# A change to a kernel

A Trainium2 kernel in raw Bass. Each change is traced through the code before it is run; then its result is given, and at the end why.

## The inputs

From the reference program:

~~~python
kernel_name = 'mk_conv_attn_hybrid_d2_conv_nhwc512_r4_d98976'
~~~

The reference program's inputs, by name, type and shape:

~~~text
x: float32 [16, 32, 32, 128]
L0_conv_qkv_w: float32 [384, 128]
L0_conv_q_bias: float32 [128]
L0_conv_v_bias: float32 [128]
L0_conv_logit_scale: float32 [16, 1, 1]
L0_conv_cpb_w1: float32 [128, 2]
L0_conv_cpb_b1: float32 [128]
L0_conv_cpb_w2: float32 [16, 128]
L0_conv_proj_w: float32 [128, 128]
L0_conv_proj_b: float32 [128]
L0_conv_norm1_g: float32 [128]
L0_conv_norm1_b: float32 [128]
L0_conv_fc1_w: float32 [512, 128]
L0_conv_fc1_b: float32 [512]
L0_conv_fc2_w: float32 [128, 512]
L0_conv_fc2_b: float32 [128]
L0_conv_norm2_g: float32 [128]
L0_conv_norm2_b: float32 [128]
L1_attn_Wqkv: float32 [128, 384]
L1_attn_Wout: float32 [128, 128]
L1_attn_bout: float32 [128]
L1_attn_conv_w: float32 [33, 1, 2, 16]
L1_ffn_gate_w: float32 [8, 128]
L1_ffn_gate_b: float32 [8]
L1_ffn_sw1: float32 [2, 512, 128]
L1_ffn_sb1: float32 [2, 512]
L1_ffn_sw2: float32 [2, 128, 512]
L1_ffn_sb2: float32 [2, 128]
L1_ffn_rw1: float32 [8, 512, 128]
L1_ffn_rb1: float32 [8, 512]
L1_ffn_rw2: float32 [8, 128, 512]
L1_ffn_rb2: float32 [8, 128]
~~~

## The kernel

This version passes the check below. Parts that the changes do not touch are left out, as marked.

~~~python
from contextlib import ExitStack
import math
import numpy as np
import concourse.bass as bass
from concourse import mybir
F32 = mybir.dt.float32
F16 = mybir.dt.float16
ALU = mybir.AluOpType
ACT = mybir.ActivationFunctionType
X = mybir.AxisListType.X
C = 128
P = 128
HW = 32
WS, SS = 8, 4
N = WS * WS
T = HW * HW
NP = T // P
NH, HD = 16, 8
AH, AD = 8, 16
LM = 64
SEG = T // LM
F = 512
NE = 8
NX = 10
FC = F // P
# ... lines 26 to 28 left out
TG = 512
NR = 2 * 16 * T // TG + NE - 1
RJ = 33
class Signal:
    def __init__(self, sem, per, by=1):
        self.sem, self.per, self.by = sem, per, by
    def at(self, turn, n):
        return turn * (self.per * self.by) + n * self.by
# ... lines 37 to 66 left out
def build(nc, NB, A, out):
    _, _, _, KY, KX = window_constants()
    with ExitStack() as ctx:
        def sb(name, shape, dt=F32):
            return ctx.enter_context(nc.sbuf_tensor(name, shape, dt))
        phase_sems = []
        def sem(name):
            phase_sems.append(nc.alloc_semaphore(name))
            return phase_sems[-1]
# ... lines 76 to 79 left out
        def signal(name, per, by=1):
            return Signal(sem(name), per, by)
# ... lines 82 to 84 left out
        psum = ctx.enter_context(nc.psum_tensor("psum", [P, 8 * 512], F32))
        def apart(eng):
            eng.sem_inc(s_apart, 1)
        def banks(i, n):
            return psum[:, 512 * i:512 * (i + n)]
        def bank(i):
            return banks(i, 1)
        ident = sb("ident", [P, P])
# ... lines 93 to 99 left out
        wvc = sb("wvc", [P, C])
        wout = sb("wout", [P, C])
        gw = sb("gw", [P, NE])
        gb = sb("gb", [P, NE])
        headmask = sb("headmask", [P, AH])
        nhalf = sb("nhalf", [P, NP])
        ones1 = sb("ones1", [1, P])
        tri16 = sb("tri16", [P, P], F16)
        ones16 = sb("ones16", [P, P], F16)
# ... lines 109 to 117 left out
        def phase_setup(c1, W):
            with ExitStack() as c2:
                def sb(name, shape, dt=F32):
                    return c2.enter_context(nc.sbuf_tensor(name, shape, dt))
# ... lines 122 to 273 left out
        def phase_attention(c1, W):
            I32 = mybir.dt.int32
            BF16 = mybir.dt.bfloat16
            def sb(name, shape, dt=F32):
                return c1.enter_context(nc.sbuf_tensor(name, shape, dt))
# ... lines 279 to 288 left out
            mT = sb("mT", [P, 2, P], F16)
            pT = sb("pT", [P, 2, 4, 2, 2 * N])
            rs = sb("rs", [P, NH])
            on = sb("on", [P, 2, C])
            onT = sb("onT", [P, 2, P])
# ... lines 294 to 298 left out
            beside = psum[:, 0:4 * 512].rearrange("q (j c) -> q j c", j=4)
            heads, turned = beside[:, :, 0:256], beside[:, :, 256:512]
            maxima = bank(7)[:, 256:320].bitcast(F16)
# ... lines 302 to 320 left out
                def real(self):
                    return not isinstance(self.b, int) or 0 <= self.b < NB
# ... lines 323 to 328 left out
            def met(eng, s, q, n=1):
                if q.real():
                    eng.wait_ge(s.sem, (s.per * s.by) * NP * q.b + s.by * (s.per * q.p + n))
# ... lines 332 to 362 left out
            with nc.Block() as block:
# ... lines 364 to 540 left out
                def _(pe):
                    high = lambda a: a.bitcast(BF16).rearrange("p (n two) -> p n two", two=2)[:, :, 1]
                    def rows(j):
                        return slice(32 * j, 32 * j + 32)
# ... lines 545 to 659 left out
        def phase_mlp(W):
            TURNS = NB // 2
            assert NB % 2 == 0
            with ExitStack() as c1:
                def sb(name, shape, dt=F32):
                    return c1.enter_context(nc.sbuf_tensor(name, shape, dt))
# ... lines 666 to 676 left out
                tr_ps, hi_ok, lo_ok, ve_ok, rstd_ok, xb_ok = (
                    signal("f_" + k, 1) for k in "tr_ps hi_ok lo_ok ve_ok rstd_ok xb_ok".split())
                h_ps, gl_ok, o_ps, st_ok, mv_ok, g_ok, x_ok = (
                    signal("f_" + k, 4) for k in "h_ps gl_ok o_ps st_ok mv_ok g_ok x_ok".split())
                class Group:
# ... lines 682 to 684 left out
                    def real(self):
                        return not isinstance(self.g, int) or 0 <= self.g < TURNS
# ... lines 687 to 690 left out
                    def rows(self, dram):
                        return dram[self.g * 2 + self.k // 2].rearrange("(t p) c -> p t c", p=P)\
                            [:, 4 * (self.k % 2):4 * (self.k % 2) + 4, :]
                def met(eng, s, q, n=1):
                    if q.real():
                        eng.wait_ge(s.sem, (s.per * s.by * 4) * q.g + s.by * (s.per * q.k + n))
# ... lines 697 to 842 left out
        def phase_landmarks(lnT, klA, xA, xTA, yA, stR, stC):
            assert NB % 2 == 0
            TURNS = NB // 2
            with ExitStack() as c1:
                def sb(name, shape, dt=F32):
                    return c1.enter_context(nc.sbuf_tensor(name, shape, dt))
                t_in = sb("l_t", [P, NP, C])
# ... lines 850 to 852 left out
                lt = sb("l_lt", [P, T])
# ... lines 854 to 867 left out
                t_land = signal("l_t_land", 1, 16)
                st_ok, mv_ok, xn_ok = (signal("l_" + k, NP) for k in ("st_ok", "mv_ok", "xn_ok"))
                var_ok, rstd_ok, lnT_ok, kl_ps, s2_ps, d2_ok, e2_ok, m2_ok, x_ok, xT_ps, xT_ok, xkeep_ok = (
# ... lines 871 to 878 left out
                class Step:
# ... lines 880 to 883 left out
                    def real(self):
                        return not isinstance(self.g, int) or 0 <= self.g < TURNS
# ... lines 886 to 889 left out
                    def image(self):
                        return self.g * 2 + self.odd
                def met(eng, s, q, n=1):
                    if q.real():
                        eng.wait_ge(s.sem, (s.per * s.by * 8) * q.g + s.by * (s.per * q.k + n))
                def known(eng, s, q, n=1):
                    if q.real():
                        eng.wait_ge(s.sem, (s.per * s.by * 2) * q.g + s.by * (s.per * q.odd + n))
# ... lines 898 to 1133 left out
        def phase_pinv(xA, xTA, yA, zA, stR, stC):
            G = min(4, NB)
            with ExitStack() as c1:
                def sb(name, shape, dt=F32):
                    return c1.enter_context(nc.sbuf_tensor(name, shape, dt))
# ... lines 1139 to 1170 left out
                with nc.Block() as block:
# ... lines 1172 to 1252 left out
                    def _(pe):
# ... lines 1254 to 1259 left out
                        def group(g):
# ... lines 1261 to 1275 left out
                            for it in range(ITERS):
                                for k in range(3):
                                    for i in range(G):
                                        if it == 0 and k == 0:
                                            pe.wait_ge(a_ok.sem, a_ok.at(g, i + 1))
                                        pe.wait_ge(t_ok.sem, t_ok.at(g, G * (n - 1) + i + 1))
                                        apart(pe)
                                        if it == 0 and k == 2:
                                            pe.wait_ge(y_in.sem, y_in.at(g, i + 1))
# ... lines 1285 to 1292 left out
                            for i in range(G):
                                pe.wait_ge(a_ok.sem, a_ok.at(g, G * ITERS + i + 1))
                                pe.wait_ge(x_in.sem, x_in.at(g, i + 1))
                                apart(pe)
                                each(n, i, AD, lambda h, q: xs[half(q), i, LM * h:LM * h + LM],
# ... lines 1298 to 1303 stand in the diff
                def sb(name, shape, dt=F32):
                    return c1.enter_context(nc.sbuf_tensor(name, shape, dt))
                def two(name, shape):
# ... lines 1307 to 1318 stand in the diff
                onT = sb("m_onT", [P, 2, P])
                xn = sb("m_xn", [P, NP, C])
                rest = sb("m_rest", [P, NP, C])
                st = sb("m_st", [P, NP, 6])
                mv = sb("m_mv", [P, NP, 2])
                rstd = sb("m_rstd", [P, NP])
                xf = sb("m_xf", [P, T])
                xh = sb("m_xh", [P, T], F16)
                lg = sb("m_lg", [P, NP, NE])
                lm = sb("m_lm", [P, NP])
                gt = sb("m_gt", [P, NP, NE, NE])
# ... lines 1330 to 1337 stand in the diff
                mk16 = sb("m_mk16", [P, NP, NE], F16)
                pb = sb("m_pb", [P, NP, NE])
                prod = sb("m_prod", [P, 2, NP, NE])
                wprod = sb("m_wprod", [P, 2, NP, NE])
                posf = sb("m_posf", [P, 2, NP])
# ... lines 1343 to 1360 stand in the diff
                gate = signal("m_gate", 15)
                pos_ps, run_ok, idx_ok, hi16_ok, xtok_ok = (
# ... lines 1363 to 1371 stand in the diff
                        self.t = self.k % NP
                        self.odd = self.k // NP
                        self.r = self.k % 2
                    def real(self):
                        return not isinstance(self.g, int) or 0 <= self.g < TURNS
# ... lines 1377 to 1380 left out
                    def image(self):
                        return self.g * 2 + self.odd
                def met(eng, s, q):
                    if q.real():
                        eng.wait_ge(s.sem, (s.by * 16) * q.g + s.by * (q.k + 1))
                def known(eng, s, q, n=1):
                    if q.real():
                        eng.wait_ge(s.sem, (s.per * s.by * 2) * q.g + s.by * (s.per * q.odd + n))
                def tiles(eng, body):
# ... lines 1390 to 1392 left out
                        for g in range(2, TURNS - 1):
                            for k in range(16):
                                body(Tile(g, k))
                    for k in range(16):
# ... lines 1397 to 1403 stand in the diff
                    def _(sp):
                        for dst, name in LOADS:
                            sp.dma_start(dst[:], A[name]).then_inc(m_load, 16)
                        def step(j):
                            x, w = j + NP, j - 2 * NP
# ... lines 1409 to 1420 stand in the diff
                        tiles(sp, step)
# ... lines 1422 to 1427 stand in the diff
                            n += 1
                        for k in range(2):
                            for half in range(2):
                                gp.wait_ge(zd_set, n)
                                gp.memset(zd[k][64 * half:64 * half + 64, :, half, AD:AD + 1], 1.0).then_inc(zd_set, 1)
# ... lines 1433 to 1442 stand in the diff
                                met(gp, w_ps, j - 2)
                                old = w - NP
                                if old.real():
                                    gp.wait_ge(sent[old.odd].sem, sent[old.odd].at(old.g + 1, 0))
                                    apart(gp)
                                for k in range(2):
                                    q = slice(64 * k, 64 * k + 64)
                                    if k:
                                        known(gp, zd_in, x, 1)
# ... lines 1452 to 1465 stand in the diff
                                if old.real():
                                    gp.wait_ge(sent[y.odd].sem, sent[y.odd].at(old.g + 1, 0))
                                apart(gp)
# ... lines 1469 to 1472 left out
                            if j.t == 5 and y.real():
                                known(gp, hi_ok, y, 2)
                                gp.tensor_copy(x16[:, y.image(), 0:T], xh[:]).then_inc(keep_ok.sem, 1)
# ... lines 1476 to 1487 left out
                        for k in range(2):
                            gp.wait_ge(sent[k].sem, sent[k].at(TURNS, 0))
                    @block.scalar
# ... lines 1491 to 1514 stand in the diff
                                ac.activation(lt[x.odd][:], lnT[:, x.image(), :], ACT.Copy).then_inc(lt_in.sem, 1)
                            if j.t == 2 and x.real():
                                for u in range(2):
                                    known(ac, qT_ps, x, u + 1)
                                    ac.activation(qT[x.odd][:, 512 * u:512 * u + 512], bank((1, 7)[u]), ACT.Copy)\
                                        .then_inc(qT_ok.sem, 1)
                            if j.t == 3 and y.real():
# ... lines 1522 to 1524 left out
                                for u in range(2):
                                    known(ac, xf_ps, y, u + 1)
                                    s = slice(512 * u, 512 * u + 512)
                                    ac.activation(xf[:, s], bank((1, 7)[u]), ACT.Copy).then_inc(xf_ok.sem, 1)
                                    ac.activation(xh[:, s], bank((1, 7)[u]), ACT.Copy).then_inc(hi_ok.sem, 1)
                            if j.t == 5 and y.real():
                                known(ac, gate, y, 3)
                                ac.activation(lg[:], lg[:], ACT.Exp).then_inc(ex_ok.sem, 1)
                        tiles(ac, step)
# ... lines 1534 to 1549 stand in the diff
                            o = bank(6)[:, 0:AH * (AD + 1)].rearrange("p (h d) -> p h d", h=AH)
                            ve.reciprocal(r1[:, q.r, :], o[:, :, AD]).then_inc(r_ok.sem, 1)
                            met(ve, r_ok, q)
                            ve.tensor_tensor(on[:, q.r, :].rearrange("p (h d) -> p h d", h=AH), o[:, :, 0:AD],
                                             r1[:, q.r, :].unsqueeze(2).to_broadcast([P, AH, AD]), ALU.mult)\
# ... lines 1555 to 1561 stand in the diff
                            ve.bn_stats(st[:, q.t, :], t2[q.odd][:, q.t, :]).then_inc(st_ok.sem, 1)
                        def gate_logits(y):
                            known(ve, lg_ps, y)
                            ve.tensor_tensor(lg[:], bank(1)[:, 0:NP * NE].rearrange("p (t e) -> p t e", e=NE),
                                             gb[:].unsqueeze(1).to_broadcast([P, NP, NE]), ALU.add).then_inc(gate.sem, 1)
                            known(ve, gate, y, 1)
                            ve.tensor_reduce(lm[:], lg[:], X, ALU.max).then_inc(gate.sem, 1)
                            known(ve, gate, y, 2)
                            ve.tensor_tensor(lg[:], lg[:], lm[:].unsqueeze(2).to_broadcast([P, NP, NE]), ALU.subtract)\
                                .then_inc(gate.sem, 1)
                        def gate_compare(y):
                            known(ve, ex_ok, y)
                            ve.tensor_reduce(lm[:], lg[:], X, ALU.add).then_inc(gate.sem, 1)
                            known(ve, gate, y, 4)
                            ve.reciprocal(lm[:], lm[:]).then_inc(gate.sem, 1)
                            known(ve, gate, y, 5)
# ... lines 1578 to 1590 stand in the diff
                                             tri[:].rearrange("p a b -> p (a b)").unsqueeze(1).to_broadcast([P, NP, NE * NE]),
                                             ALU.mult).then_inc(gate.sem, 1)
                            known(ve, gate, y, 9)
                            flat = lambda a: a[:].rearrange("p t a b -> p (t a b)")
                            ve.tensor_tensor(flat(gt), flat(gt), flat(eq), ALU.add).then_inc(gate.sem, 1)
                            known(ve, gate, y, 10)
                            ve.tensor_reduce(rank[:].rearrange("p t e -> p (t e)"), gt[:].rearrange("p t a b -> p (t a) b"),
                                             X, ALU.add).then_inc(gate.sem, 1)
                            known(ve, gate, y, 11)
                            known(ve, run_ok, y - NP)
                            for k in range(2):
                                ve.tensor_scalar(sel[:, k], rank[:], float(k), None, ALU.is_equal).then_inc(gate.sem, 1)
                            ve.tensor_scalar(mk16[:], rank[:], 2.0, None, ALU.is_lt).then_inc(gate.sem, 1)
                            known(ve, gate, y, 14)
                            known(ve, cwT_ps, y - NP)
                            ve.tensor_tensor(cwl[:], mk16[:], lg[:], ALU.mult).then_inc(gate.sem, 1)
# ... lines 1607 to 1612 left out
                        def positions(w):
# ... lines 1614 to 1616 left out
                            ve.tensor_reduce(red[:], mk16[:].rearrange("p t e -> p e t"), X, ALU.add).then_inc(pos.sem, 1)
                            known(ve, pos, w, 1)
                            ve.tensor_tensor(prod[:].rearrange("p k t e -> p k (t e)"),
                                             sel[:].rearrange("p k t e -> p k (t e)"),
                                             pb[:].rearrange("p t e -> p (t e)").unsqueeze(1).to_broadcast([P, 2, NP * NE]),
                                             ALU.mult).then_inc(pos.sem, 1)
                            known(ve, pos, w, 2)
                            ve.tensor_tensor(run16[:], run16[:], red[:], ALU.add).then_inc(run_ok.sem, 1)
                            known(ve, pos, w, 3)
                            ve.tensor_reduce(posf[:].rearrange("p k t -> p (k t)"), prod[:].rearrange("p k t e -> p (k t) e"),
                                             X, ALU.add).then_inc(pos.sem, 1)
                            old = w - 2 * NP
                            if old.real():
                                ve.wait_ge(sent[w.odd].sem, sent[w.odd].at(old.g + 1, 0))
                            known(ve, pos, w, 4)
                            ve.tensor_copy(idxl[w.odd][:], posf[:]).then_inc(idx_ok.sem, 1)
                            ve.tensor_copy(posA[:, w.image(), :], posf[:].rearrange("p k t -> p (k t)")).then_inc(pos.sem, 1)
# ... lines 1634 to 1640 stand in the diff
                                for u in range(2):
# ... lines 1642 to 1654 stand in the diff
                                    ve.bn_aggr(mv[:, t, :], st[:, t, :]).then_inc(mv_ok.sem, 1)
# ... lines 1656 to 1663 stand in the diff
                                known(ve, xtok_ok, y - NP)
                                for t in range(NP):
                                    ve.tensor_scalar(xn[:, t, :], t2[y.odd][:, t, :], mv[:, t, 0:1], rstd[:, t:t + 1],
                                                     ALU.subtract, ALU.mult).then_inc(xn_ok.sem, 1)
                            if j.t == 5 and y.real():
# ... lines 1669 to 1671 left out
                                ve.tensor_tensor(x16[:, y.image(), T:2 * T], xf[:], xh[:], ALU.subtract).then_inc(lo_ok.sem, 1)
                            if j.t == 6 and y.real():
                                gate_compare(y)
                            if j.t == 7 and y.real():
                                gate_choose(y)
                        tiles(ve, step)
# ... lines 1678 to 1701 stand in the diff
                                pe.transpose(bank(0)[:, 0:P], on[:, q.r, :], ident[:]).then_inc(onT_ps.sem, 1)
                            if j.t == 0 and w.real():
                                known(pe, gate, w, 15)
                                known(pe, hi_ok, w, 2)
# ... lines 1706 to 1708 left out
                                i.then_inc(cwT_ps.sem, 1)
                            def normed_first(u):
                                known(pe, qT_ok, x, u + 1)
                                known(pe, b_ok, w, 2)
                                for t in range(4 * u, 4 * u + 4):
                                    known(pe, xn_ok, y, t + 1)
                                    i = pe.transpose(bank((1, 7)[u])[:, (t % 4) * P:(t % 4 + 1) * P], xn[:, t, :], ident[:])
# ... lines 1716 to 1723 stand in the diff
                                else:
                                    pe.wait_ge(run_set, 1)
                                at = bank(6)[:, 256:256 + NP * NE]
                                pe.matmul(at, tri16[:], mk16[:].rearrange("p t e -> p (t e)"), start=True, stop=False,
                                          skip_group_check=True)
                                for d in range(1, NP):
                                    pe.matmul(at[:, d * NE:NP * NE], ones16[:], mk16[:, 0:NP - d].rearrange("p t e -> p (t e)"),
                                              start=False, stop=False, skip_group_check=True)
# ... lines 1732 to 1753 stand in the diff
                                    i = pe.matmul(bank((1, 7)[t // 4])[:, (t % 4) * C:(t % 4 + 1) * C], cwT[:, t * P:(t + 1) * P],
                                                  b2r[:], start=True, stop=True)
                                i.then_inc(b_ps.sem, 1)
                            if j.t == 2 and x.real():
# ... lines 1758 to 1772 left out
        def phase_experts(lnT, posA, wts):
            NRC = NR * FC
            NQ = 2 * NB
            NC = NRC + NQ * 2 * FC
            with ExitStack() as c1:
                def sb(name, shape, dt=F32):
                    return c1.enter_context(nc.sbuf_tensor(name, shape, dt))
# ... lines 1780 to 1810 left out
                h_ps, g_ok, hi_a, hi_v, lo_ok, y_ps = (sem("e_" + k) for k in "h_ps g_ok hi_a hi_v lo_ok y_ps".split())
# ... lines 1812 to 1831 left out
                with nc.Block() as block:
                    @block.sync
                    def _(sp):
# ... lines 1835 to 1839 left out
                        for e in range(NE):
                            at = sp.value_load(pad[0:1, e:e + 1], min_val=0, max_val=NE * RJ * TG)
# ... lines 1842 to 1891 left out
                    def _(ac):
                        ac.wait_ge(tab_ok, 2)
                        for c in range(NC):
                            e, f = place(c)
                            if routed(c) and f == 0:
                                own = ac.value_load(tab[0:1, 0, c // FC:c // FC + 1], min_val=0, max_val=NX - 1)
# ... lines 1898 to 1909 left out
                    def _(ve):
# ... lines 1911 to 1945 left out
                        def packed(e):
                            pos = posA[:].rearrange("p b i -> p (b i)")
# ... lines 1948 to 1978 left out
                        for c in range(NC):
# ... lines 1980 to 1996 left out
                            else:
                                q, at = (c - NRC) // (2 * FC), (c - NRC) % (2 * FC)
# ... lines 1999 to 2008 left out
                    def _(pe):
# ... lines 2010 to 2021 left out
                        own = {}
# ... lines 2023 to 2042 left out
                        def output(c):
# ... lines 2044 to 2054 left out
                            for t in range(4):
                                o = bank(4 + n % 2)[:, C * t:C * t + C]
                                g = slice(t * P, t * P + P)
                                pe.matmul(o, ghi[:, c % 4, g], w2hi[:, e, f, :], start=first and t == 0, stop=False,
                                          skip_group_check=True)
                                pe.matmul(o, ghi[:, c % 4, g], w2lo[:, e, f, :], start=False, stop=False,
                                          skip_group_check=True)
                                i = pe.matmul(o, glo[:, c % 4, g], w2hi[:, e, f, :], start=False, stop=True,
                                              skip_group_check=True)
# ... lines 2064 to 2079 left out
        klA = sb("klA", [P, NB, LM])
        zA = sb("zA", [P, NB, 4 * AD])
        with ExitStack() as c2:
            def sb2(name, shape):
                return c2.enter_context(nc.sbuf_tensor(name, shape, F32))
# ... lines 2085 to 2097 left out
def host_arrays(inp):
    rel, queries, keys, _, _ = window_constants()
    f = lambda a: np.ascontiguousarray(a)
    rows = lambda a, *s: f(np.broadcast_to(np.reshape(a, (1, *s)), (P, *s)))
    I = {k: np.asarray(v) for k, v in inp.items()}
# ... lines 2103 to 2107 left out
    hh, cc = np.meshgrid(np.arange(AH), np.arange(AD), indexing="ij")
    hh, cc = hh.reshape(-1), cc.reshape(-1)
    convT = kernel_w[hh[None, :] - hh[:, None] + 16, cc[None, :] % 2, cc[:, None]]
    convmask = (cc[None, :] // 2 == cc[:, None] // 2).astype(np.float32)
# ... lines 2112 to 2117 stand in the diff
    for k in range(2):
        e = p // 32 + 4 * k
        esel[p, k, e] = 1.0
        rid16[:, k] = e + 2
# ... lines 2122 to 2127 left out
    return {
        "x": f(I["x"]).reshape(-1, T, C),
        "ident": np.eye(P, dtype=np.float32), "ident16": np.eye(P, dtype=np.float16),
        "tri16": np.triu(np.ones((P, P), np.float16), 1), "ones16": np.ones((P, P), np.float16),
# ... lines 2132 to 2138 stand in the diff
        "wqkT": f(L0("qkv_w").T), "qb": rows(np.concatenate([L0("q_bias"), np.zeros_like(L0("q_bias"))]), 2 * C),
        "projT": f(L0("proj_w").T), "projb": rows(L0("proj_b"), C),
        "vbcol": f(np.broadcast_to(L0("v_bias")[:, None], (C, P))),
        "g1": rows(L0("norm1_g"), C), "be1": rows(L0("norm1_b"), C),
# ... lines 2143 to 2149 left out
def kernel(**inputs):
# ... lines 2151 to 2156 left out
    NB = arrays["in_x"].shape[0]
# ... lines 2158 to 2161 left out
~~~

## The check

Each version is built for the chip and then run in the instruction-level simulator with its race detector on. The run must end, and the outputs must be finite and agree with the reference within bounds. A version can fail by a data race, a semaphore race, a deadlock, NaN or inf, wrong values, a read of memory that it has not written, or a refusal by the build. The simulator fills memory that was never written with NaN and refuses most reads of bytes that still belong to an earlier tile.

## Change 1, to the kernel above

~~~diff
--- before.py
+++ after.py
@@ -1298,6 +1298,7 @@
                                      lambda h, q: ay[half(q), i, h, LM:LM + AD], stride=AD)
                         groups(pe, group)
         def phase_mix(lnT, klA, zA, posA, wts):
+            BF16 = mybir.dt.bfloat16
             assert NB % 2 == 0
             TURNS = NB // 2
             with ExitStack() as c1:
@@ -1307,12 +1308,18 @@
                     return [sb(f"{name}{k}", shape) for k in range(2)]
                 t_in = two("m_t", [P, NP, C])
                 lt = two("m_lt", [P, T])
-                klm = two("m_klm", [P, AH, LM])
+                kl2 = two("m_kl2", [P, 2, LM])
                 zd = two("m_zd", [P, 4, 2, AD + 1])
                 qT = two("m_qT", [P, T])
                 t2 = two("m_t2", [P, NP, C])
-                m1 = sb("m_m1", [P, 2, AH])
-                e1 = sb("m_e1", [P, 2, AH, LM])
+                mq = sb("m_mq", [P, 2, P], BF16)
+                mT = sb("m_mT", [P, 2, P], BF16)
+                minus = sb("m_minus", [P, P])
+                minus16 = sb("m_minus16", [P, P], BF16)
+                ident_b = sb("m_ident", [P, P], BF16)
+                hm2 = sb("m_hm2", [P, 2])
+                bo2 = sb("m_bo2", [64, C], F16)
+                bo16 = sb("m_bo16", [64, C], F16)
                 p1T = sb("m_p1T", [P, 2, 4, P])
                 r1 = sb("m_r1", [P, 2, AH])
                 on = sb("m_on", [P, 2, C])
@@ -1330,8 +1337,7 @@
                 eq = sb("m_eq", [P, NP, NE, NE])
                 tri = sb("m_tri", [P, NE, NE])
                 bout = sb("m_bout", [P, C])
-                b2r = sb("m_b2r", [NE, C])
-                b2s = sb("m_b2s", [P, 2, C])
+                b2r = sb("m_b2r", [NE + 2, C])
                 rank = sb("m_rank", [P, NP, NE])
                 cwl = sb("m_cwl", [P, NP, NE])
                 sel = sb("m_sel", [P, 2, NP, NE])
@@ -1343,18 +1349,19 @@
                 red = sb("m_red", [P, NE])
                 idxl = [sb(f"m_idxl{k}", [P, 2, NP], mybir.dt.int32) for k in range(2)]
                 xt16 = [sb(f"m_xt16{k}", [P, NP, 2, C], F16) for k in range(2)]
-                cwT = sb("m_cwT", [NE, T])
+                cwT = sb("m_cwT", [NE + 2, T])
                 x16 = lnT[:].bitcast(F16)
                 m_load = sem("m_load")
-                b2s_ok = sem("m_b2s_ok")
+                made = sem("m_made")
+                bo_ok = sem("m_bo_ok")
                 zd_set = sem("m_zd_set")
                 run_set = sem("m_run_set")
                 wp_ok = signal("m_wp_ok", 1)
                 t_land = signal("m_t_land", 1, 16)
                 stored = signal("m_stored", 1, 16)
-                lt_in, klm_ok, tb_ok, var_ok, rstd_ok, keep_ok, lo_ok, lg_ps, ex_ok, cwT_ps, b_ps, r_out = (
-                    signal("m_" + k, 1) for k in "lt_in klm_ok tb_ok var_ok rstd_ok keep_ok lo_ok lg_ps ex_ok cwT_ps b_ps "
-                                                 "r_out".split())
+                lt_in, klm_ok, var_ok, rstd_ok, keep_ok, lo_ok, lg_ps, ex_ok, cwT_ps, b_ps = (
+                    signal("m_" + k, 1) for k in "lt_in klm_ok var_ok rstd_ok keep_ok lo_ok lg_ps ex_ok cwT_ps "
+                                                 "b_ps".split())
                 zd_in, qT_ps, qT_ok, xf_ps, xf_ok, hi_ok, cwT_ok, b_ok = (
                     signal("m_" + k, 2) for k in "zd_in qT_ps qT_ok xf_ps xf_ok hi_ok cwT_ok b_ok".split())
                 mv_ok, xn_ok = signal("m_mv_ok", NP), signal("m_xn_ok", NP)
@@ -1363,9 +1370,13 @@
                     signal("m_" + k, 1) for k in "pos_ps run_ok idx_ok hi16_ok xtok_ok".split())
                 pos = signal("m_pos", 5)
                 sent = [signal(f"m_sent{k}", 2 * NP, 16) for k in range(2)]
-                s_ps, mx_ok, d_ok, e_ok, eT_ps, eT_ok, o_ps, r_ok, on_ok, onT_ps, onT_ok, w_ps, t2_ok, st_ok = (
-                    signal("m_" + k, 1) for k in "s_ps mx_ok d_ok e_ok eT_ps eT_ok o_ps r_ok on_ok onT_ps onT_ok w_ps t2_ok "
+                s_ps, mx_ok, mT_ps, mT_ok, t_ps, pr_ok, o_ps, r_ok, on_ok, onT_ps, onT_ok, w_ps, t2_ok, st_ok = (
+                    signal("m_" + k, 1) for k in "s_ps mx_ok mT_ps mT_ok t_ps pr_ok o_ps r_ok on_ok onT_ps onT_ok w_ps t2_ok "
                                                  "st_ok".split())
+                beside = psum[:, 2 * 512:6 * 512].rearrange("p (j c) -> p j c", j=4)
+                heads = [beside[:, :, P * k:P * k + P] for k in range(2)]
+                turned = beside[:, :, 2 * P:3 * P]
+                maxima = bank(6)[:, 384:448].bitcast(BF16)
                 class Tile:
                     def __init__(self, g, k):
                         self.g, self.k = (g + k // 16 if k // 16 or isinstance(g, int) else g), k % 16
@@ -1397,7 +1408,7 @@
                         body(Tile(TURNS - 1, k))
                     for k in range(2 * NP):
                         body(Tile(TURNS, k))
-                LOADS = ((tri, "tri"), (bout, "bout"), (b2r, "b2r"), (b2s, "b2s"), (tri16, "tri16"),
+                LOADS = ((tri, "tri"), (bout, "bout"), (b2r, "b2r"), (minus, "minus"), (tri16, "tri16"),
                          (ebase, "ebase"), (rconst, "rconst"), (rid16, "rid16"))
                 with nc.Block() as block:
                     @block.sync
@@ -1409,12 +1420,10 @@
                             if j.t == 1 and x.real():
                                 met(sp, t2_ok, j - 2)
                                 apart(sp)
-                                known(sp, tb_ok, x - NP)
-                                apart(sp)
                                 sp.dma_start(t_in[x.odd][:], mid[x.image()].rearrange("(t p) c -> p t c", p=P))\
                                     .then_inc(t_land.sem, 16)
                             if j.t == 2 and w.real():
-                                known(sp, r_out, w)
+                                known(sp, b_ok, w, 2)
                                 apart(sp)
                                 sp.dma_start(res[w.image()].rearrange("(t p) c -> p t c", p=P), rest[:])\
                                     .then_inc(stored.sem, 16)
@@ -1422,6 +1431,9 @@
                         sp.wait_ge(stored.sem, stored.at(NB, 0))
                     @block.gpsimd
                     def _(gp):
+                        gp.memset(mq[:].rearrange("p r c -> p (r c)"), 0.0).then_inc(made, 1)
+                        gp.memset(cwT[:], 1.0).then_inc(made, 1)
+                        gp.memset(bo2[:], 0.0).then_inc(made, 1)
                         n = 0
                         for k in range(2):
                             gp.memset(zd[k][:], 0.0).then_inc(zd_set, 1)
@@ -1433,10 +1445,9 @@
                                 n += 1
                         gp.wait_ge(zd_set, n)
                         gp.wait_ge(m_load, 16 * len(LOADS))
-                        gp.wait_ge(b2s_ok, 1)
                         def step(j):
                             x, y, w = j + NP, j - NP, j - 2 * NP
-                            if j.t == 0 and y.real():
+                            if j.t == 1 and y.real():
                                 known(gp, var_ok, y)
                                 gp.tensor_tensor(rstd[:], rstd[:], nhalf[:, 0:NP], ALU.pow).then_inc(rstd_ok.sem, 1)
                             if j.t == 1 and x.real():
@@ -1452,14 +1463,6 @@
                                     gp.tensor_copy(zd[x.odd][q, :, k, 0:AD],
                                                    zA[q, x.image(), :].rearrange("p (h d) -> p h d", h=4)).then_inc(zd_in.sem, 1)
                                 known(gp, zd_in, x, 2)
-                            if j.t == 2 and w.real():
-                                known(gp, b_ok, w, 2)
-                                gp.tensor_tensor(rest[:], rest[:], b2s[:, 0, :].unsqueeze(1).to_broadcast([P, NP, C]), ALU.add)\
-                                    .then_inc(r_out.sem, 1)
-                            if j.t == 3 and x.real():
-                                known(gp, t_land, x)
-                                gp.tensor_tensor(t_in[x.odd][:], t_in[x.odd][:], bout[:].unsqueeze(1).to_broadcast([P, NP, C]),
-                                                 ALU.add).then_inc(tb_ok.sem, 1)
                             if j.t == 3 and y.real():
                                 known(gp, xn_ok, y, NP)
                                 old = y - 2 * NP
@@ -1491,24 +1494,25 @@
                     def _(ac):
                         def step(j):
                             x, y, w = j + NP, j - NP, j - 2 * NP
-                            if j.real():
-                                met(ac, eT_ps, j)
-                                met(ac, o_ps, j - 2)
-                                ac.activation(p1T[:, j.r].rearrange("p a c -> p (a c)"), bank(4 + j.r), ACT.Copy)\
-                                    .then_inc(eT_ok.sem, 1)
-                            q = j - 1
+                            q = j - 2
                             if q.real():
                                 met(ac, onT_ps, q)
                                 met(ac, w_ps, q - 2)
                                 ac.activation(onT[:, q.r, :], bank(0)[:, 0:P], ACT.Copy).then_inc(onT_ok.sem, 1)
+                            if j.real():
+                                met(ac, t_ps, j)
+                                met(ac, o_ps, j - 2)
+                                ac.activation(p1T[:, j.r], turned, ACT.Exp).then_inc(pr_ok.sem, 1)
                             q = j + 1
                             if q.real():
-                                met(ac, d_ok, q)
-                                ac.activation(e1[:, q.r], e1[:, q.r], ACT.Exp).then_inc(e_ok.sem, 1)
+                                met(ac, mT_ps, q)
+                                met(ac, t_ps, q - 2)
+                                ac.activation(mT[:, q.r, :], maxima, ACT.Copy).then_inc(mT_ok.sem, 1)
                             if j.t == 0 and w.real():
                                 known(ac, cwT_ps, w)
+                                ac.wait_ge(made, 2)
                                 for u in range(2):
-                                    ac.activation(cwT[:, 512 * u:512 * u + 512], bank((1, 7)[u])[0:NE, :], ACT.Copy)\
+                                    ac.activation(cwT[0:NE, 512 * u:512 * u + 512], bank((1, 7)[u])[0:NE, :], ACT.Copy)\
                                         .then_inc(cwT_ok.sem, 1)
                             if j.t == 1 and x.real():
                                 met(ac, w_ps, j - 2)
@@ -1534,16 +1538,21 @@
                     @block.vector
                     def _(ve):
                         ve.wait_ge(m_load, 16 * len(LOADS))
-                        ve.tensor_tensor(b2s[:, 0, :], b2s[:, 0, :], b2s[:, 1, :], ALU.add).then_inc(b2s_ok, 1)
+                        ve.tensor_copy(ident_b[:], ident[:]).then_inc(bo_ok, 1)
+                        ve.tensor_copy(minus16[:], minus[:]).then_inc(bo_ok, 1)
+                        ve.tensor_reduce(hm2[:], headmask[:].rearrange("p (j g) -> p g j", g=2), X, ALU.add).then_inc(bo_ok, 1)
+                        ve.tensor_copy(bo16[:], bout[0:64, :]).then_inc(bo_ok, 1)
+                        ve.wait_ge(made, 3)
+                        ve.tensor_copy(bo2[0:1, :], bout[0:1, :]).then_inc(bo_ok, 1)
+                        ve.wait_ge(bo_ok, 4)
+                        ve.tensor_tensor(bo2[32:33, :], bout[32:33, :], bo16[32:33, :], ALU.subtract).then_inc(bo_ok, 1)
+                        ve.wait_ge(bo_ok, 6)
                         ve.memset(run16[:], 0.0).then_inc(run_set, 1)
-                        def soft(q):
+                        def top(q):
                             met(ve, s_ps, q)
-                            met(ve, eT_ps, q - 2)
-                            s = bank(2 + q.r).rearrange("p (h l) -> p h l", h=AH)
-                            ve.tensor_reduce(m1[:, q.r, :], s, X, ALU.max).then_inc(mx_ok.sem, 1)
-                            met(ve, mx_ok, q)
-                            ve.tensor_tensor(e1[:, q.r], s, m1[:, q.r, :].unsqueeze(2).to_broadcast([P, AH, LM]),
-                                             ALU.subtract).then_inc(d_ok.sem, 1)
+                            met(ve, mT_ps, q - 2)
+                            ve.tensor_reduce(mq[:, q.r, :].rearrange("p (j c) -> p j c", j=4)[:, :, 0:2],
+                                             heads[q.r].rearrange("p j (g l) -> p j g l", g=2), X, ALU.max).then_inc(mx_ok.sem, 1)
                         def normed(q):
                             met(ve, o_ps, q)
                             met(ve, onT_ps, q - 2)
@@ -1555,7 +1564,7 @@
                                 .then_inc(on_ok.sem, 1)
                         def add_out(q):
                             met(ve, w_ps, q)
-                            known(ve, tb_ok, q)
+                            known(ve, t_land, q)
                             ve.tensor_tensor(t2[q.odd][:, q.t, :], bank(0)[:, C:2 * C], t_in[q.odd][:, q.t, :], ALU.add)\
                                 .then_inc(t2_ok.sem, 1)
                             met(ve, t2_ok, q)
@@ -1578,13 +1587,10 @@
                             ve.tensor_tensor(lg[:], lg[:], lm[:].unsqueeze(2).to_broadcast([P, NP, NE]), ALU.mult)\
                                 .then_inc(gate.sem, 1)
                             known(ve, gate, y, 6)
-                            for t in range(NP):
-                                other = lg[:, t, :].unsqueeze(1).to_broadcast([P, NE, NE])
-                                own = lg[:, t, :].unsqueeze(2).to_broadcast([P, NE, NE])
-                                i1 = ve.tensor_tensor(eq[:, t], other, own, ALU.is_equal)
-                                i2 = ve.tensor_tensor(gt[:, t], other, own, ALU.is_gt)
-                            i1.then_inc(gate.sem, 1)
-                            i2.then_inc(gate.sem, 1)
+                            other = lg[:].unsqueeze(2).to_broadcast([P, NP, NE, NE])
+                            own = lg[:].unsqueeze(3).to_broadcast([P, NP, NE, NE])
+                            ve.tensor_tensor(eq[:], other, own, ALU.is_equal).then_inc(gate.sem, 1)
+                            ve.tensor_tensor(gt[:], other, own, ALU.is_gt).then_inc(gate.sem, 1)
                         def gate_choose(y):
                             known(ve, gate, y, 8)
                             ve.tensor_tensor(eq[:].rearrange("p t a b -> p t (a b)"), eq[:].rearrange("p t a b -> p t (a b)"),
@@ -1634,7 +1640,7 @@
                         def step(j):
                             x, y, w = j + NP, j - NP, j - 2 * NP
                             if (j + 1).real():
-                                soft(j + 1)
+                                top(j + 1)
                             if j.t == 1 and w.real():
                                 known(ve, b_ps, w)
                                 known(ve, stored, w - NP)
@@ -1642,13 +1648,13 @@
                                     ve.tensor_tensor(rest[:, 4 * u:4 * u + 4, :].rearrange("p t c -> p (t c)"), bank((1, 7)[u]),
                                                      t2[w.odd][:, 4 * u:4 * u + 4, :].rearrange("p t c -> p (t c)"), ALU.add)\
                                         .then_inc(b_ok.sem, 1)
-                            if j.real():
-                                normed(j)
+                            if (j - 1).real():
+                                normed(j - 1)
+                            if (j - 2).real():
+                                add_out(j - 2)
                             if j.t == 1 and w.real():
                                 positions(w)
-                            if (j - 1).real():
-                                add_out(j - 1)
-                            if j.t == 0 and y.real():
+                            if j.t == 1 and y.real():
                                 for t in range(NP):
                                     met(ve, st_ok, y + t)
                                     apart(ve)
@@ -1656,8 +1662,8 @@
                                 known(ve, mv_ok, y, NP)
                                 ve.tensor_scalar(rstd[:], mv[:, :, 1], 1e-5, None, ALU.add).then_inc(var_ok.sem, 1)
                             if j.t == 2 and x.real():
-                                ve.tensor_tensor(klm[x.odd][:], klA[:, x.image(), :].unsqueeze(1).to_broadcast([P, AH, LM]),
-                                                 headmask[:].unsqueeze(2).to_broadcast([P, AH, LM]), ALU.mult)\
+                                ve.tensor_tensor(kl2[x.odd][:], klA[:, x.image(), :].unsqueeze(1).to_broadcast([P, 2, LM]),
+                                                 hm2[:].unsqueeze(2).to_broadcast([P, 2, LM]), ALU.mult)\
                                     .then_inc(klm_ok.sem, 1)
                             if j.t == 2 and y.real():
                                 known(ve, rstd_ok, y)
@@ -1678,24 +1684,37 @@
                     @block.tensor
                     def _(pe):
                         pe.wait_ge(m_load, 16 * len(LOADS))
+                        pe.wait_ge(bo_ok, 6)
+                        pe.wait_ge(made, 3)
+                        high = lambda a: a.bitcast(BF16).rearrange("p (n two) -> p n two", two=2)[:, :, 1]
+                        def rows(j):
+                            return slice(32 * j, 32 * j + 32)
                         def step(j):
                             x, y, w = j + NP, j - NP, j - 2 * NP
-                            if j.real():
-                                met(pe, e_ok, j)
-                                met(pe, eT_ok, j - 2)
-                                for h in range(4):
-                                    i = pe.transpose(bank(4 + j.r)[:, h * P:(h + 1) * P],
-                                                     e1[:, j.r, 2 * h:2 * h + 2, :].rearrange("p a l -> p (a l)"), ident[:])
-                                i.then_inc(eT_ps.sem, 1)
-                            q = j + 2
+                            if j.t == 2 and w.real():
+                                known(pe, pos, w, 1)
+                            q = j + 1
                             if q.real():
                                 known(pe, qT_ok, q, q.t // 4 + 1)
                                 known(pe, klm_ok, q)
-                                met(pe, d_ok, j)
-                                pe.matmul(bank(2 + q.r), qT[q.odd][:, q.t * P:(q.t + 1) * P],
-                                          klm[q.odd][:].rearrange("p h l -> p (h l)"), start=True, stop=True)\
-                                    .then_inc(s_ps.sem, 1)
+                                met(pe, pr_ok, q - 2)
+                                met(pe, mx_ok, q - 1)
+                                for r in range(4):
+                                    i = pe.matmul(heads[q.r][:, r, :], high(qT[q.odd][rows(r), q.t * P:(q.t + 1) * P]),
+                                                  high(kl2[q.odd][rows(r)].rearrange("p g l -> p (g l)")), start=True, stop=True)
+                                i.then_inc(s_ps.sem, 1)
                             q = j - 1
+                            if q.real():
+                                met(pe, pr_ok, q)
+                                known(pe, zd_in, q, 2)
+                                met(pe, on_ok, q - 1)
+                                met(pe, mT_ok, q + 1)
+                                for h in range(4):
+                                    n = 2 * (AD + 1)
+                                    i = pe.matmul(bank(6)[:, n * h:n * h + n], p1T[:, q.r, h, :],
+                                                  zd[q.odd][:, h].rearrange("p a d -> p (a d)"), start=True, stop=True)
+                                i.then_inc(o_ps.sem, 1)
+                            q = j - 2
                             if q.real():
                                 met(pe, on_ok, q)
                                 met(pe, t2_ok, q - 1)
@@ -1716,8 +1735,35 @@
                                 i.then_inc(xf_ps.sem, 1)
                             if j.t == 3 and y.real():
                                 normed_first(0)
+                            if j.real():
+                                met(pe, mx_ok, j + 1)
+                                met(pe, pr_ok, j - 1)
+                                met(pe, mT_ok, j)
+                                for r in range(4):
+                                    pe.matmul(turned[:, r, :], minus16[rows(r), :], mT[rows(r), j.r, :], start=True, stop=False,
+                                              skip_group_check=True)
+                                for r in range(4):
+                                    i = pe.matmul(turned[:, r, :], kl2[j.odd][rows(r)].rearrange("p g l -> p (g l)"),
+                                                  qT[j.odd][rows(r), j.t * P:(j.t + 1) * P], start=False, stop=True,
+                                                  skip_group_check=True)
+                                i.then_inc(t_ps.sem, 1)
+                            q = j - 2
+                            if q.real():
+                                met(pe, onT_ok, q)
+                                pe.matmul(bank(0)[:, C:2 * C], onT[:, q.r, :], wout[:], start=True, stop=False)
+                                pe.matmul(bank(0)[:, C:2 * C], lt[q.odd][:, q.t * P:(q.t + 1) * P], wvc[:], start=False,
+                                          stop=False)
+                                pe.matmul(bank(0)[:, C:2 * C], ones16[0:64, :], bo2[:], start=False, stop=True)\
+                                    .then_inc(w_ps.sem, 1)
+                            q = j + 1
+                            if q.real():
+                                met(pe, mx_ok, q)
+                                met(pe, mT_ok, q - 1)
+                                met(pe, on_ok, q - 2)
+                                pe.transpose(maxima, mq[:, q.r, :], ident_b[:]).then_inc(mT_ps.sem, 1)
                             if j.t == 1 and w.real():
                                 met(pe, on_ok, j - 1)
+                                met(pe, mT_ok, j + 1)
                                 known(pe, gate, w, 15)
                                 if (w - NP).real():
                                     known(pe, run_ok, w - NP)
@@ -1732,22 +1778,6 @@
                                 pe.matmul(at.rearrange("p (t e) -> p t e", e=NE), ones16[:],
                                           run16[:].unsqueeze(1).to_broadcast([P, NP, NE]), start=False, stop=True,
                                           skip_group_check=True).then_inc(pos_ps.sem, 1)
-                            if j.t == 2 and w.real():
-                                known(pe, pos, w, 1)
-                            if j.real():
-                                met(pe, eT_ok, j)
-                                known(pe, zd_in, j, 2)
-                                met(pe, on_ok, j - 1)
-                                for h in range(4):
-                                    n = 2 * (AD + 1)
-                                    i = pe.matmul(bank(6)[:, n * h:n * h + n], p1T[:, j.r, h, :],
-                                                  zd[j.odd][:, h].rearrange("p a d -> p (a d)"), start=True, stop=True)
-                                i.then_inc(o_ps.sem, 1)
-                            if q.real():
-                                met(pe, onT_ok, q)
-                                pe.matmul(bank(0)[:, C:2 * C], onT[:, q.r, :], wout[:], start=True, stop=False)
-                                pe.matmul(bank(0)[:, C:2 * C], lt[q.odd][:, q.t * P:(q.t + 1) * P], wvc[:], start=False,
-                                          stop=True).then_inc(w_ps.sem, 1)
                             if j.t == 0 and w.real():
                                 known(pe, cwT_ok, w, 2)
                                 for t in range(NP):
@@ -2112,6 +2142,7 @@
     headmask = np.zeros((P, AH), np.float32)
     headmask[np.arange(P), hh] = 0.25
     p = np.arange(P)
+    minus = -(p[:, None] % 32 == p[None, :] // LM).astype(np.float32)
     tile_of = p % 32
     esel = np.zeros((P, 2, NE), np.float32)
     rid16 = np.zeros((P, 4), np.float16)
@@ -2132,7 +2163,7 @@
         "ebase": rows(np.arange(NE, dtype=np.float32) * (RJ * TG), NE), "rconst": f(rconst), "rid16": rid16,
         "i64": i64, "tri": rows(np.tril(np.ones((NE, NE), np.float32), -1), NE, NE), "wqkv2": f(wqkv2), "wvT": f(wqkv2[:, 2 * C:].T), "wout": f(I["L1_attn_Wout"]),
         "bout": rows(I["L1_attn_bout"], C), "gw": f(I["L1_ffn_gate_w"].T), "gb": rows(I["L1_ffn_gate_b"], NE),
-        "b2r": f(I["L1_ffn_rb2"]), "b2s": rows(I["L1_ffn_sb2"], 2, C), "headmask": headmask,
+        "b2r": f(np.concatenate([I["L1_ffn_rb2"], I["L1_ffn_sb2"]])), "minus": minus, "headmask": headmask,
         "b1": f(bb.reshape(NX, FC, P).transpose(2, 0, 1)), "convT": f(convT), "convmask": convmask,
         "w1": f(w1.transpose(2, 0, 1)).reshape(P, NX * F),
         "w2": f(w2.reshape(NX, C, FC, P).transpose(3, 0, 2, 1)).reshape(P, NX * F),
~~~

### Trace

1. Hunks in order.
   - `phase_mix` gains `BF16`.
   - Buffers: `klm`, `m1`, `e1`, `b2s` go. `kl2`, `mq`, `mT`, `minus`, `minus16`, `ident_b`, `hm2`, `bo2`, `bo16` come. `b2r` and `cwT` grow from 8 to 10 rows.
   - Semaphores: `made`, `bo_ok`, `mT_ps`, `mT_ok`, `t_ps`, `pr_ok` replace `b2s_ok`, `tb_ok`, `r_out`, `d_ok`, `e_ok`, `eT_ps`, `eT_ok`. PSUM views are `heads` and `turned` (banks 2-5) and `maxima` (bank 6, 384:448).
   - Sync: the `tb_ok` wait goes, and the store waits on `b_ok`.
   - GpSimd: three memsets come, the `rstd` power moves from `j.t == 0` to `j.t == 1`, and two adds go.
   - Scalar: onT is for `j - 2`, `p1T` is an Exp of `turned`, and `mT` is copied for `j + 1`.
   - Vector: setup copies, `top`, `normed(j - 1)`, `add_out(j - 2)`. The variance block moves to `j.t == 1`. `kl2` is formed and the comparisons are fused.
   - Tensor: new score, o, turned, w and maxima order. The host arrays follow.

2. Operands and first writers. `mq`, `ident_b` and `maxima` are all bf16, and `bank(6)[:, 384:448]` is 64 words, so 128 bf16. `minus16` and `mT` are bf16, and `ones16` and `bo2` are f16. `mq` is zeroed before `made` reaches 3, and Vector waits `made, 3` before its steps. `bo_ok` receives ident_b 1, minus16 2, hm2 3, bo16 4, bo2 row 0 5, row 32 6, which matches the waits for 4 and 6. `cwT` rows 8 and 9 stay 1.0 and pair with the two appended `b2r` rows. `cwT` is written by Scalar only after `made` 2. The buffers close, and removing `e1` (4096 B) and the two `klm` (2048 B each) frees more than the additions take.

3. Do heads and turned collide in banks 2-5? Scores for j+1 wait `pr_ok` of j-1 and `mx_ok` of j. The turned matmuls for j wait `mx_ok` of j+1 and `pr_ok` of j-1. So Vector has left `heads` before TensorE writes `turned`, and Scalar's Exp of j follows `t_ps` of j. Scores for j+2 wait `pr_ok` of j. The Trainium skill's PSUM page forbids two engines on one bank and quadrant together, and these waits keep them apart. Each r has its own bank 2+r, so no two row tiles share a bank. The accumulating pair for one r has no other start=True in its bank between its two matmuls. Closed.

4. Does bank 6 collide? o for j-1 waits `on_ok` of j-2 and `mT_ok` of j. The maxima transpose for j+1 waits `on_ok` of j-1 and `mT_ok` of j. Positions wait `on_ok` of j-1 and `mT_ok` of j+1, and the next step begins with `known(pe, pos, w, 1)`. The line in `positions` that reads the bank is left out. On the printed waits, Vector reading o and Scalar reading maxima alternate. Closed.

5. Reuse of inputs. At `j.t == 1`, x = j+8 reuses the slot whose last tile was j-2. Sync waits `t2_ok` of j-2. Scalar's `lt` copy waits `w_ps` of j-2, and GpSimd's `zd` refill waits `w_ps` of j-2. `add_out` now waits `t_land`, which matches the removed `tb_ok`. The one-step lag of `add_out` is thus already covered here, because `j.t == 1` names j-2 as the last tile.

6. Does the basic pipeline advance? PE step j issues scores(j+1), o(j-1), onT(j-2), turned(j), w(j-2), maxima(j+1).
   - Vector answers top(j+1), normed(j-1), add_out(j-2). Scalar answers onT(j-2), pr(j), mT(j+1).
   - turned(j) needs `mx_ok(j+1)`, the first item of Vector step j.
   - w(j-2) needs `onT_ok(j-2)`, the first item of Scalar step j.
   - maxima(j+1) needs `on_ok(j-1)`, whose `o_ps` was issued earlier in the same PE step.
   - At t=1 Vector also waits `b_ps`, issued at the end of PE's preceding step, whose `cwT_ok` comes from Scalar at t=0.
   - No cycle here.

7. The moved variance block. Vector at `j.t == 1` runs:
   `for t in range(NP):` / `met(ve, st_ok, y + t)` / `apart(ve)` / `ve.bn_aggr(mv[:, t, :], st[:, t, :])`.
   Is `y + t` still the right set of tiles? `y = j - NP`, and `x = j + NP` shows that adding an integer moves by tiles. Before the change, the block ran at `j.t == 0`: j = (0, 8), y = (0, 0), y+t covering 0 to 7. `add_out(j - 1)`, which is add_out(7), had run just above it. That closed.

8. After the change, the first real case is j = (0, 9), with y = (0, 1). `y + t` covers tiles 1 to 8. For t=7 the wait names tile 8: `s.by * 16 * 0 + 1 * (8 + 1)` = 9. Tile 8 is real with g = 0, so `met` does not skip it.

9. How many increments of `st_ok` have been issued by then? Its only printed source is `ve.bn_stats(...).then_inc(st_ok.sem, 1)` in `add_out`, once per tile. In step (0, 9), `add_out(j - 2)` handles tile 7, so tiles 0 to 7 give 8. Tile 8's `bn_stats` is in `add_out(j - 2)` of step (0, 10), later in Vector's own program. Vector waits for 9 with 8 available, and its queue cannot reach the ninth.

10. Could a left-out line rescue it? Lines 1377-1380 hold the Tile arithmetic, but `j + NP`, `j - 2` and the `q.k + 1` target fix its meaning. No printed line resets y to the image's tile 0. The other t=1 users take `known`, which depends on the image only and does not shift with `y.t`. Only this loop uses `met` with `y + t`, so only it shifts. `mv`, `st` and `rstd` indices still cover 0 to 7.

11. Consequences. With Vector stopped, `var_ok` for image 0 is never raised, so GpSimd stops at `known(gp, var_ok, y)`. PE also stops in step (0, 10): scores for 11 need `mx_ok(10)`, which was given, but o(9) needs `on_ok(8)`, also given, and then `turned(10)` needs `mx_ok(11)`, which never comes. Everything then waits on Vector.

12. Remaining places. The fused comparisons have two independent outputs, each incrementing `gate` once, so 8 stays the total before `gate_choose`. The store waits `b_ok` 2, after both adds into `rest`. Both close.

13. Ranking. Bank sharing, buffer reuse and initialisation close on printed waits. The self-wait on `st_ok` for tile 8 is certain on every schedule, on the first image's variance block. The forecast is that Vector waits for its own later instruction and the kernel hangs.

Verdict before the run: it deadlocks (chance of passing: 4 in 100).

### Result

The version failed with a semaphore race.

~~~text
SemaphoreRace: DVE (I-38068) waits for semaphore $108 m_t_land >= 16, which can be met by SP (I-35366) (incremented it to 16) and also by SP (I-35368) (incremented it to 32): on hardware the wait may pass after either.
~~~

## Trying a fix

The wait is DVE's I-38068, `known(ve, t_land, q)` in `add_out`, for image 0: 32 * 0 + 16 * (0 + 1) = 16. SP's I-35366 and I-35368 are the loads of images 0 and 1. Image 1's load stands at j = (0, 1), where `met(sp, t2_ok, j - 2)` names an unreal tile and waits for nothing. The deleted `known(sp, tb_ok, x - NP)` had held it until GpSimd saw image 0 land. Step 5 matched only `add_out`'s side. Now both loads can be in flight on `t_land`, their partial increments mixing. SP must wait for the preceding load's `t_land`, which orders every later load too, without restoring the removed add. The `st_ok` fault of steps 8 and 9 stands behind this one, so `y - 1 + t` restores tiles 0 to 7.

~~~diff
--- before.py
+++ after.py
@@ -1421,4 +1421,6 @@
                                 met(sp, t2_ok, j - 2)
                                 apart(sp)
+                                known(sp, t_land, x - NP)
+                                apart(sp)
                                 sp.dma_start(t_in[x.odd][:], mid[x.image()].rearrange("(t p) c -> p t c", p=P))\
                                     .then_inc(t_land.sem, 16)
@@ -1657,5 +1659,5 @@
                             if j.t == 1 and y.real():
                                 for t in range(NP):
-                                    met(ve, st_ok, y + t)
+                                    met(ve, st_ok, y - 1 + t)
                                     apart(ve)
                                     ve.bn_aggr(mv[:, t, :], st[:, t, :]).then_inc(mv_ok.sem, 1)
~~~

Each load's increments now follow the full count of the load before it, so the increment to 32 comes after the one to 16. SP waits only on its own earlier DMA, so no cycle arises, and the first image skips the wait. At j = (0, 9) the variance loop now asks `st_ok` for at most 8, which `add_out` of tile 7 supplies. What remains is risk in left-out waits and numerical bounds that the early stop hid. Chance of passing: 80 in 100.

The patched version passed the check.

The run confirms that the two edits together pass; neither was tried alone, and no chip run was made. The patch cures the race and keeps the removed adds out. Consecutive loads do not overlap, as in the kernel before the change, although their slots differ. That SP "must" wait is too strong: one `t_land` semaphore per slot, as `sent` has, would also keep the counts apart. The count of at most 8 for `y - 1 + t` rests on the Tile arithmetic of lines 1377 to 1380, which is left out. "SP waits only on its own earlier DMA" holds for the added wait alone: SP also waits on `t2_ok` before a load and `b_ok` before a store.

## Why change 1 failed

The Trainium skill's DMA page gives the rule: DMAs in flight on one semaphore can fill each other's count from engines that finish early. An increment that a wait did not count is safe when ordered after that wait or after the increments it counted. Before the change, `tb_ok` made SP issue the next load after GpSimd's landing wait had passed, so both orders held. A chip could read an unlanded `t_in` (not run).

The trace in hindsight. Step 5 went wrong. It said `add_out` now waits `t_land`, "which matches the removed `tb_ok`". That covers Vector's data wait alone. Step 1 listed the removal of SP's own `tb_ok` wait, but no step asked what it had ordered. Counting `t_land` for the first two loads, with the unreal tile skipped by `met`, would have shown both in flight.

The arithmetic of steps 7 to 10 holds: `met(ve, st_ok, y + t)` asks for 9 where 8 exist. The patched version has `y - 1 + t` instead, so it does not have this second fault. A hang in the failing version is likely once the race is gone, but was not run. Step 13 ranked it first, although Vector's first `t_land` wait comes at j = (0, 2), seven steps before the variance block at j = (0, 9), and so was reached first.

To carry over. When a change removes a wait, ask whether it ordered an increment of a semaphore that some other wait tests. For each wait that counts one DMA but not a later one on the same semaphore, check that the later DMA is issued after that wait has passed or after the counted DMA is known to have landed. Start from the first trips, where `real()` can skip the waits that remain.
